# A change to a kernel

A Trainium2 kernel in raw Bass. Each change is traced through the code before it is run; then its result is given, and at the end why.

## The inputs

The reference program's inputs, by name, type and shape:

~~~text
x: int32 [8, 512]
L0_tok_W: float32 [8000, 192]
L0_attn_time_decay: float32 [192]
L0_attn_time_first: float32 [192]
L0_attn_time_mix_k: float32 [1, 1, 192]
L0_attn_time_mix_v: float32 [1, 1, 192]
L0_attn_time_mix_r: float32 [1, 1, 192]
L0_attn_Wk: float32 [192, 192]
L0_attn_Wv: float32 [192, 192]
L0_attn_Wr: float32 [192, 192]
L0_attn_Wo: float32 [192, 192]
L0_ffn_w_router: float32 [4, 192]
L0_ffn_gamma1: float32 [192]
L0_ffn_beta1: float32 [192]
L0_ffn_w1: float32 [1344, 192]
L0_ffn_b1: float32 [1344]
L0_ffn_w2: float32 [384, 960]
L0_ffn_b2: float32 [384]
L1_attn_ln1_w: float32 [192]
L1_attn_ln1_b: float32 [192]
L1_attn_ln2_w: float32 [192]
L1_attn_ln2_b: float32 [192]
L1_attn_in_proj_w: float32 [902, 192]
L1_attn_conv_w: float32 [512, 4]
L1_attn_conv_b: float32 [512]
L1_attn_dt_bias: float32 [6]
L1_attn_A_log: float32 [6]
L1_attn_D_skip: float32 [6]
L1_attn_ssm_norm_w: float32 [384]
L1_attn_out_proj_w: float32 [192, 384]
L1_attn_fc1_w: float32 [768, 192]
L1_attn_fc2_w: float32 [192, 384]
L1_ffn_Wr: float32 [192, 8]
L1_ffn_w1: float32 [8, 192, 768]
L1_ffn_w3: float32 [8, 192, 768]
L1_ffn_w2: float32 [8, 768, 192]
L1_ffn_s1: float32 [192, 768]
L1_ffn_s3: float32 [192, 768]
L1_ffn_s2: float32 [768, 192]
~~~

## The kernel

This version passes the check below. Parts that the changes do not touch are left out, as marked.

~~~python
from contextlib import ExitStack, contextmanager
import concourse.bass as bass
from concourse import mybir
ALU = mybir.AluOpType
ACT = mybir.ActivationFunctionType
F32 = mybir.dt.float32
BF16 = mybir.dt.bfloat16
I32 = mybir.dt.int32
AX_X = mybir.AxisListType.X
P = 128
C = 192
CH = C // 2
B, T = 8, 512
N = B * T
NB = N // P
J = T // P
# ... lines 17 to 56 left out
def setup_constants(kit):
    nc = kit.nc
    sb = tile_maker(nc, kit.ctx)
    kit.h = sb("h", [P, NB, C])
    kit.ident = sb("ident", [P, P])
    kit.ident16 = sb("ident16", [P, P], BF16)
    kit.minus_half = sb("minus_half", [P, 8])
    kit.passed = kit.pool_dma_sem("passed")
    made = kit.sem("const_made")
    with nc.Block() as block:
        @block.gpsimd
        def _(pool):
            pool.memset(kit.ident[:, :], 0.0).then_inc(made, 1)
            pool.memset(kit.ident16[:, :], 0.0).then_inc(made, 1)
            pool.memset(kit.minus_half[:, :], -0.5).then_inc(made, 1)
            pool.wait_ge(made, 3)
            for m in (kit.ident, kit.ident16):
                pool.affine_select(out=m[:, :], in_=m[:, :], compare_op=ALU.not_equal, fill=1.0, base=0,
                                   pattern=[[-1, P]], channel_multiplier=1).then_inc(made, 1)
            pool.wait_ge(made, 5)
def ln_stats(dve, src, stats, mv, var_eps, eps):
# ... lines 78 to 80 left out
    for j in range(J):
        dve.bn_aggr(mv[:, j, :], stats[:, j, :])
    dve.drain()
    return dve.tensor_scalar(var_eps[:, :], mv[:, :, 1], float(eps), None, ALU.add)
def ln_rstd(kit, pool, rstd, var_eps):
    return pool.tensor_tensor(rstd[:, :], var_eps[:, :], kit.minus_half[:, 0:J], ALU.pow)
def ln_apply(dve, out, src, mv, rstd):
    for j in range(J):
        last = dve.tensor_scalar(out[:, j, :], src[:, j, :], mv[:, j, 0:1], rstd[:, j:j + 1],
                                 ALU.subtract, ALU.mult)
    return last
# ... lines 92 to 96 left out
class MoeInputs:
    def __init__(self, sb):
# ... lines 99 to 106 left out
        self.mv = sb("c_mv", [P, J, 2])
# ... lines 108 to 124 left out
def embed_and_route(kit, a, x1, bands, dealt, moe, work, spare):
    nc = kit.nc
    R = B * EXPERTS0
    with kit.phase() as ctx:
        sb, ps = tile_maker(nc, ctx), psum_maker(nc, ctx)
        tokens = sb("tokens", [P, NB], I32)
        tok_f = sb("tok_f", [P, NB])
        in_vocab = sb("in_vocab", [P, NB])
        tok_tmp = sb("tok_tmp", [P, NB])
        row_of = sb("row_of", [P, NB], I32)
        stats = sb("stats", [P, 2, J, 6])
        mv = sb("mv", [P, 2, J, 2])
# ... lines 137 to 152 left out
        first = sb("first", [P, 3])
        mix = sb("mix", [P, 2, 3, 3])
        wm = sb("wm", [P, 3, 3, 2, C])
        wo = sb("wo", [P, 3, C])
        w_router = sb("w_router", [P, 2, EXPERTS0])
        x1T = sb("b_xT", [P, 2, 2, T])
        probs = sb("probs", [P, NB, EXPERTS0])
        peak = sb("peak", [P, NB])
        mass = sb("mass", [P, NB])
        bits = sb("bits", [P, 1], I32)
        cand = sb("b_cand", [P, 3], I32)
        next3 = sb("b_next3", [P, 3], I32)
        three = sb("b_three", [P, QUARTS, 3], I32)
        add = sb("b_add", [P, 1], I32)
        above = sb("b_above", [P, 1])
        reach = sb("b_reach", [P, 3])
        count3 = sb("b_count3", [P, 3])
        count = sb("count", [P, 1])
        room = sb("room", [P, 1])
        ps_w = ps("a_ps_w", [P, BANKS_A, T])
# ... lines 173 to 179 stand in the diff
        taken = qden[:, 1, 0:2 * P].rearrange("p (w t) -> p w t", w=2)
        ones, same, before = (away[:, 0, i * P:(i + 1) * P] for i in range(3))
        repeat = away[0:R, 1, 0:P]
        ps_s = ps_w[:, 0, 0:P]
        ps_b = ps_w[:, 1, 0:2 * J * R].rearrange("p (w j r) -> p w j r", w=2, j=J)
        ps_k = ps_w[:, 2, 0:8]
        ps_same = ps_w[:, 3, 0:P]
        (small_in, w_loaded, rows_ready, folded, zeroed, cleared, var_ready, rstd_ready, xn_ready, w_psum, w_read,
         met, gaps_ready, exps_ready, z_ready, out_psum, h_done, x1_ready, den_ready, logit_psum, logit_read) = kit.sems(
            "a_small_in a_w_loaded a_rows_ready a_folded a_zeroed a_cleared a_var_ready a_rstd_ready a_xn_ready a_w_psum "
            "a_w_read a_met a_gaps_ready a_exps_ready a_z_ready a_out_psum a_h_done a_x1_ready a_den_ready a_logit_psum "
            "a_logit_read")
        three_set, repeat_set, same_psum, same_ready, before_ready, counted, total_ready, ranked, offset_ready = kit.sems(
            "b_three_set b_repeat_set b_same_psum b_same_ready b_before_ready b_counted b_total_ready b_ranked b_offset_ready")
        shifted, exp_ready, probs_ready, score_psum, taken_ready, taken_psum = kit.sems(
            "b_shifted b_exp_ready b_probs_ready b_score_psum b_taken_ready b_taken_psum")
        moe_in, y_var, y_rstd, y_norm, y_scaled = kit.sems("a_moe_in a_y_var a_y_rstd a_y_norm a_y_scaled")
        rows_in = [kit.pool_dma_sem(f"a_rows_in{n}") for n in range(PAIRSEQ)]
        order = front_order()
        place = {key: n for n, key in enumerate(order)}
        block = ctx.enter_context(nc.Block())
        @block.sync
        def _(sp):
# ... lines 203 to 211 left out
            for e in range(E8):
                sp.dma_start(dealt[e * CAP:(e + 1) * CAP, :].rearrange("(p r) c -> p (r c)", p=P), zeros)\
# ... lines 214 to 222 left out
        def _(pool):
            def gather(p):
                for b in range(2 * J * p, 2 * J * (p + 1)):
                    pool.indirect_dma_start(
                        out=kit.h[:, b, :], out_offset=None, in_=a["emb"],
                        in_offset=bass.IndirectOffsetOnAxis(ap=row_of[:, b:b + 1], axis=0)
# ... lines 229 to 269 left out
        def _(dve):
            normed = [0]
            def norm_pair(p, into):
# ... lines 273 to 275 left out
                for u in range(2):
                    s = 2 * p + u
                    ln_stats(dve, kit.h[:, s * J:(s + 1) * J, :], stats[:, u], mv[:, u], var_eps[:, u], 1e-5)\
                        .then_inc(var_ready, 1)
                for u in range(2):
                    s = 2 * p + u
                    dve.wait_ge(rstd_ready, n + u + 1)
                    last = ln_apply(dve, into(u), kit.h[:, s * J:(s + 1) * J, :], mv[:, u], rstd[:, u])
# ... lines 284 to 289 left out
            def norm_sums(p):
                if p == 2:
                    dve.wait_ge(cleared, 16 * E8)
                norm_pair(p, lambda u: x1[:, (2 * p + u) * J:(2 * p + u + 1) * J, :]).then_inc(x1_ready, 1)
# ... lines 294 to 342 left out
            def add_rows(p):
                for u in range(2):
                    s = 2 * p + u
                    blocks = slice(s * J, (s + 1) * J)
                    dve.wait_ge(out_psum, s + 1)
                    dve.tensor_tensor(kit.h[:, blocks, :], kit.h[:, blocks, :], ps_rows[:, u * J:(u + 1) * J, 0:C],
# ... lines 349 to 356 left out
            dve.tensor_scalar(in_vocab[:, :], tok_f[:, :], float(VOCAB), None, ALU.is_lt)
            dve.tensor_scalar(tok_f[:, :], tok_f[:, :], 0.0, float(VOCAB), ALU.max, ALU.min)
            dve.drain()
            dve.tensor_tensor(in_vocab[:, :], in_vocab[:, :], tok_tmp[:, :], ALU.mult)
            dve.tensor_scalar(tok_f[:, :], tok_f[:, :], -float(VOCAB), None, ALU.add)
# ... lines 362 to 364 left out
            dve.tensor_scalar(row_of[:, :], tok_f[:, :], float(VOCAB), None, ALU.add).then_inc(rows_ready, 1)
            dve.memset(zeros, 0.0).then_inc(zeroed, 1)
# ... lines 367 to 383 left out
            for p in range(PAIRSEQ):
# ... lines 385 to 394 left out
                else:
                    ln_stats(dve, x1[:, 0:J, :], moe.stats, moe.mv, moe.var_eps, 1e-6).then_inc(y_var, 1)
                    dve.wait_ge(y_rstd, 1)
                    ln_apply(dve, moe.y[:, :, 0:C], x1[:, 0:J, :], moe.mv, moe.rstd).then_inc(y_norm, 1)
# ... lines 399 to 402 left out
            dve.tensor_copy(repeat.rearrange("p (j r) -> p j r", j=J),
                            kit.ident[0:R, 0:R].unsqueeze(1).broadcast_to([R, J, R])).then_inc(repeat_set, 1)
# ... lines 405 to 433 left out
            def two_bits(q):
                dve.wait_ge(total_ready, q + 1)
                dve.tensor_scalar(reach[:, :], ps_k[:, 4:7], float(CAP0), 0.0, ALU.is_ge, ALU.add, accum_out=above[:, :])
                dve.drain()
                dve.tensor_scalar(add[:, :], above[:, :], float(1 << (TOP_BIT - 1 - 2 * q)), None, ALU.mult)
# ... lines 439 to 452 left out
            dve.tensor_scalar(room[:, :], ps_k[:, 0:1], -1.0, float(CAP0), ALU.mult, ALU.add)
# ... lines 454 to 472 left out
        def _(pe):
# ... lines 474 to 478 left out
            def turned(p):
                pe.wait_ge(xn_ready, p + 1)
                for i in range(3):
                    dst = bank(("x", p, i))
                    for j in range(J):
                        last = pe.transpose(dst[:, j * P:(j + 1) * P], xn[:, j, i * P:(i + 1) * P], kit.ident[:, :])
# ... lines 485 to 534 left out
            def routed(p):
                pe.wait_ge(x1_ready, p + 1)
                for u in range(2):
                    for c in range(2):
                        n, rows = (P, slice(0, P)) if c == 0 else (C - P, slice(P, C))
                        dst = bank(("t", p, u, c))
                        for j in range(J):
                            last = pe.transpose(dst[0:n, j * P:(j + 1) * P], x1[:, (2 * p + u) * J + j, rows], kit.ident[:, :])
# ... lines 543 to 577 left out
            pe.transpose(ps_s, prob_rows[:, :, :, :].rearrange("p j b e -> p (j b e)"), kit.ident[:, :]).then_inc(score_psum, 1)
# ... lines 579 to 587 left out
            for w in range(2):
                last = pe.transpose(ps_b[:, w, :, :].rearrange("p j r -> p (j r)"), taken[:, w, :], kit.ident[:, :])
            last.then_inc(taken_psum, 1)
        @block.scalar
        def _(act):
# ... lines 593 to 595 left out
            def turned(p):
                if p > 1:
                    act.wait_ge(w_psum, place[("r", p - 2, 2)] + 1)
                for i in range(3):
                    act.activation(xT[:, p % 2, i, 1:T + 1], bank(("x", p, i)), ACT.Copy).then_inc(w_read, 1)
            def keys(p, i):
                if p > 0:
                    act.wait_ge(met, p)
                act.activation(kT[:, i, :], bank(("k", p, i)), ACT.Copy).then_inc(w_read, 1)
            def values(p, i):
                if p > 1:
                    act.wait_ge(z_ready, p - 1)
                act.activation(vT[:, p % 2, i, :], bank(("v", p, i)), ACT.Copy).then_inc(w_read, 1)
# ... lines 609 to 625 left out
            def routed(p):
                for u in range(2):
                    if p > 0:
                        act.wait_ge(logit_psum, 2 * (p - 1) + u + 1)
                    for c in range(2):
                        n = P if c == 0 else C - P
                        act.activation(x1T[0:n, u, c, :], bank(("t", p, u, c))[0:n, :], ACT.Copy).then_inc(w_read, 1)
# ... lines 633 to 671 left out
GS = 4 * J
LEAD = GS + 4
# ... lines 674 to 677 left out
def maxima_of(n):
    return [] if n in NO_MAXIMA else [LEAD + BETWEEN + n - sum(m < n for m in NO_MAXIMA)]
# ... lines 680 to 714 left out
def moe_attention_ffn(kit, a, x1, bands, moe, ssm, spread):
    nc = kit.nc
    with kit.phase() as ctx:
        sb, ps = tile_maker(nc, ctx), psum_maker(nc, ctx)
        gamma, beta, w1, w2_mlp, w2_att, b2 = moe.gamma, moe.beta, moe.w1, moe.w2_mlp, moe.w2_att, moe.b2
        stats, mv, var_eps, rstd, y = moe.stats, moe.mv, moe.var_eps, moe.rstd, moe.y
# ... lines 721 to 807 left out
        def _(pool):
            def finish_y(t):
                blocks = slice(t * J, (t + 1) * J)
# ... lines 811 to 818 left out
                for n, (lo, hi) in enumerate(BANDS):
                    pool.tensor_tensor(y[:, :, lo:hi], y[:, :, lo:hi], bc(bands[:, 0, blocks, n], hi - lo), ALU.mult)
                pool.tensor_copy(y[:, :, C], bands[:, 0, blocks, 0]).then_inc(y_ready, 1)
            def finish_h(t):
                blocks = slice(t * J, (t + 1) * J)
                pool.tensor_tensor(kit.h[:, blocks, :], kit.h[:, blocks, :], x1[:, blocks, :], ALU.add)
                pool.wait_ge(o_read, 2 * t + 2)
                for n, (lo, hi) in enumerate(BANDS):
                    pool.tensor_tensor(o[:, :, lo:hi], o[:, :, lo:hi], bc(bands[:, 1, blocks, n], hi - lo), ALU.mult)
                pool.drain()
                pool.tensor_tensor(kit.h[:, blocks, :], kit.h[:, blocks, :], o[:, :, :], ALU.add).then_inc(h_done, 1)
# ... lines 830 to 837 left out
            pool.tensor_tensor(last, last, x1[:, (B - 1) * J:B * J, :], ALU.add).then_inc(x_added, 1)
# ... lines 839 to 841 left out
        def _(dve):
            def norm_stats(t):
                blocks = slice(t * J, (t + 1) * J)
                dve.drain()
                ln_stats(dve, x1[:, blocks, :], stats, mv, var_eps, 1e-6).then_inc(var_ready, 1)
            def norm_apply(t):
                blocks = slice(t * J, (t + 1) * J)
                dve.wait_ge(rstd_ready, t)
                dve.wait_ge(w_psum, filled["y", t - 1, 1])
                ln_apply(dve, y[:, :, 0:C], x1[:, blocks, :], mv, rstd).then_inc(yn_ready, 1)
# ... lines 852 to 907 left out
            def between(t):
                for n in range(LEAD, LEAD + BETWEEN):
                    if n == LEAD + 2:
# ... lines 911 to 965 left out
            for n in range(LEAD + BETWEEN):
# ... lines 967 to 978 left out
            for k in range(2):
                o_copy(B - 1, k)
                two, blocks = slice(2 * k, 2 * k + 2), slice((B - 1) * J + 2 * k, (B - 1) * J + 2 * k + 2)
                for n, (lo, hi) in enumerate(BANDS):
                    dve.tensor_tensor(o[:, two, lo:hi], o[:, two, lo:hi], bc(bands[:, 1, blocks, n], hi - lo), ALU.mult)
# ... lines 984 to 986 left out
                dve.tensor_tensor(kit.h[:, blocks, :], kit.h[:, blocks, :], o[:, two, :], ALU.add)
        @block.tensor
        def _(pe):
# ... lines 990 to 992 left out
            def y_transpose(t, c):
# ... lines 994 to 996 left out
                for j in range(J):
                    last = pe.transpose(bank(key)[0:CH + c, j * P:(j + 1) * P], y[:, j, c * CH:(c + 1) * CH + c],
                                        kit.ident[:, :])
# ... lines 1000 to 1030 left out
            def max_transpose(t, g):
# ... lines 1032 to 1034 left out
                pe.transpose(bank(key)[0:4 * J, 0:P], neg_max[:, 4 * g:4 * g + 4, :], kit.ident[:, :])\
# ... lines 1036 to 1056 left out
            def att_transpose(t, g):
# ... lines 1058 to 1060 left out
                for j in range(J):
                    last = pe.transpose(bank(key)[:, j * P:(j + 1) * P], att[:, u, j * P:(j + 1) * P], kit.ident[:, :])
                last.then_inc(w_psum, 1)
            def xa_transpose(t, c):
# ... lines 1065 to 1067 left out
                for j in range(J):
                    last = pe.transpose(bank(key)[0:CH, j * P:(j + 1) * P], xa[:, j, c * CH:(c + 1) * CH],
                                        kit.ident[:, :])
# ... lines 1071 to 1088 left out
            def between(t):
                first = iter(range(LEAD, LEAD + BETWEEN))
# ... lines 1091 to 1150 left out
            for n in range(LEAD + BETWEEN):
# ... lines 1152 to 1166 left out
        def _(act):
            def y_copy(t, c):
                key = ("y", t, c)
                act.wait_ge(w_psum, filled[key])
                act.activation(yT[0:CH + c, c, :], bank(key)[0:CH + c, :], ACT.Copy).then_inc(w_by_act, 1)
# ... lines 1172 to 1175 left out
            def xa_copy(t, c):
                key = ("xa", t, c)
                act.wait_ge(w_psum, filled[key])
                act.activation(xaT[:, c, :], bank(key)[0:CH, :], ACT.Copy).then_inc(w_by_act, 1)
            def att_copy(t, g):
# ... lines 1181 to 1184 left out
                act.activation(att[:, (t * G3 + g) % 2, :], ps_a[:, :], ACT.Copy).then_inc(a_read, 1)
# ... lines 1186 to 1230 left out
        last, first = t >= 0, t + 1 < B
# ... lines 1232 to 1254 left out
class SsmInputs:
# ... lines 1256 to 1270 left out
    def norm_sums(self, dve, rows):
        for j in range(J):
            dve.bn_stats(self.stats1[:, j, :], rows[:, j, :])
# ... lines 1274 to 1282 left out
    def norm_rows(self, dve, rows, xm):
        for dst, k in ((self.y, 1), (xm, 0)):
            for j in range(J):
                dve.tensor_scalar(dst[:, j, 0:C], rows[:, j, :], self.mv1[:, j, 0:1], self.rstd1[:, k, j:j + 1],
# ... lines 1287 to 1294 left out
def state_space_block(kit, a, ssm):
    nc = kit.nc
    with kit.phase() as ctx:
# ... lines 1298 to 1354 left out
        (loaded, made, sel_ready, tables, picks, a_exp, w_scaled, w_psum, y_psum, c_moved, v1_ready, r1_ready, y_ready, abs_ready, e_ready, u_ready,
# ... lines 1356 to 1386 left out
        def _(pool):
# ... lines 1388 to 1390 left out
            def make():
                pool.memset(ones[:, :], 1.0).then_inc(made, 1)
                pool.memset(after16[:, :, :], 0.0).then_inc(made, 1)
                pool.wait_ge(made, 2)
                pool.affine_select(out=upto[:, :], in_=ones[:, :], compare_op=ALU.is_ge, fill=0.0, base=0,
                                   pattern=[[1, P]], channel_multiplier=-1).then_inc(made, 1)
                pool.affine_select(out=past[:, :], in_=ones[:, :], compare_op=ALU.is_ge, fill=0.0, base=-1,
                                   pattern=[[-1, P]], channel_multiplier=1).then_inc(made, 1)
                pool.affine_select(out=after16[:, :, :], in_=after16[:, :, :], compare_op=ALU.is_ge, fill=LOWEST_LOG,
                                   base=0, pattern=[[0, 4], [1, P]], channel_multiplier=-1).then_inc(made, 1)
# ... lines 1401 to 1421 left out
        def _(dve):
# ... lines 1423 to 1543 left out
            def apply_2(t):
                dve.wait_ge(r2_ready, t + 1)
                ln_apply(dve, y2[:, :, 0:C], x2, mv2, rstd2)
# ... lines 1547 to 1634 left out
        def _(pe):
# ... lines 1636 to 1642 left out
            def turn_rows(k, t, c):
# ... lines 1644 to 1650 left out
                for j in range(J):
                    last = pe.transpose(bank(key)[:, j * P:(j + 1) * P], src[:, j, c * P:(c + 1) * P], kit.ident[:, :])
# ... lines 1653 to 1659 left out
            def projections(*keys):
                for n, key in enumerate(keys):
# ... lines 1662 to 1671 left out
                    else:
                        w, col, rows = weights(key)
                        pe.matmul(bank(key), w[half, 1, col:col + P], rows[half, 1, :], start=True, stop=False)
                for key in keys:
# ... lines 1676 to 1679 left out
                    else:
                        w, col, rows = weights(key)
                        last = pe.matmul(bank(key), w[:, 0, col:col + P], rows[:, 0, :], start=False, stop=True)
                    last.then_inc(w_psum, 1)
            def running_sums(t):
                key = ("sums", t, 0)
                pe.wait_ge(log_ready, t + 1)
                if t == 0:
                    pe.wait_ge(made, 5)
# ... lines 1689 to 1719 left out
            def turn_x(t, j):
# ... lines 1721 to 1724 left out
                for m in range(KD):
                    last = pe.transpose(bank(key)[:, m * P:(m + 1) * P], conv[:, t % 2, m, j * P:(j + 1) * P],
                                        kit.ident[:, :])
                last.then_inc(w_psum, 1)
            def turn_b(t):
                key = ("bt", t, 0)
                free(key)
                for j in range(J):
                    last = pe.transpose(bank(key)[:, j * DS:(j + 1) * DS], conv[0:DS, t % 2, 3, j * P:(j + 1) * P],
                                        kit.ident[0:DS, 0:DS])
# ... lines 1735 to 1777 left out
            def turn_gated(t, j):
# ... lines 1779 to 1782 left out
                for m in range(KD):
                    last = pe.transpose(bank(key)[:, m * P:(m + 1) * P], yy[:, m, j * P:(j + 1) * P], kit.ident[:, :])
# ... lines 1785 to 1850 left out
        def _(act):
# ... lines 1852 to 1857 left out
            def x_copy(t, i):
# ... lines 1859 to 1864 left out
                act.activation(xin[:, m, TAPS - 1:], bank(key), ACT.Copy)
# ... lines 1866 to 1904 left out
            def cb_copy(t):
# ... lines 1906 to 1909 left out
                act.activation(cb[:, :, :].rearrange("p j n -> p (j n)"), bank(key), ACT.Copy).then_inc(by_act["cb"], 1)
            def b_copy(t):
                key = ("bt", t, 0)
                act.wait_ge(w_psum, place[key] + 1)
                act.activation(b_tm[:, :, :].rearrange("p j n -> p (j n)"), bank(key)[:, 0:J * DS], ACT.Copy)\
# ... lines 1915 to 1954 left out
                    for m in range(KD):
                        gate_silu(t, m)
                if t + 2 < B:
                    affine("y", t + 2, 0)
                    affine("y", t + 2, 1)
            act.activation(neg_a[:, :], neg_a[:, :], ACT.Exp).then_inc(a_exp, 1)
            affine("y", 0, 0)
            affine("y", 0, 1)
            act.wait_ge(sel_ready, 1)
            act.activation(unpick[:, :, :], bc(sel[:, :], P), ACT.Copy, scale=-1.0).then_inc(tables, 1)
            act.activation(pick_half[:, :, :], bc(sel[:, :], HP), ACT.Copy).then_inc(tables, 1)
            for t in range(-1, B):
                turn(t)
E8 = 8
INNER = 4 * C
IT = INNER // P
CAP = 1280
SLOTS = E8 * CAP
NOWHERE = float(1 << 20)
LO = P // E8
# ... lines 1975 to 1981 stand in the diff
TILES = E8 * CHUNKS
IP = IT // 2
FR = IT + 2
def past(eng, sem, n):
    if n > 0:
        eng.wait_ge(sem, n)
def experts_tower(kit, a, dealt, out, out_rows):
    nc = kit.nc
    with kit.phase() as ctx:
        sb, ps = tile_maker(nc, ctx), psum_maker(nc, ctx)
        V = [P, NB, E8]
        x1 = sb("e_x1", [P, NB, CX])
        xT = sb("e_xT", [P, B, 2, T])
        wr = sb("wr", [P, 2, E8])
        s13 = sb("e_s13", [P, 3, INNER])
        s2 = sb("e_s2", [P, IT, C])
        stats = sb("e_stats", [P, 2, J, 6])
        mv = sb("e_mv", [P, 2, J, 2])
        var_eps = sb("e_var_eps", [P, 2, J])
        rstd = sb("e_rstd", [P, 2, J])
        gate = sb("e_gate", [P, 2, T])
        f = sb("e_f", [P, FR, T])
        tag = sb("r_tag", [P, NB], I32)
        weight = sb("weight", [P, 2, NB])
        slot = sb("slot", [P, 2, NB], I32)
# ... lines 2007 to 2010 left out
        peak = sb("r_peak", [P, 2, NB])
        mass = sb("r_mass", [P, NB])
        slot_f = sb("slot_f", [P, 2, NB])
        rows = sb("r_rows", [P, 2, P])
# ... lines 2015 to 2020 left out
        before = sb("before", [P, P])
# ... lines 2022 to 2029 left out
        add = sb("r_add", [P, 1], I32)
# ... lines 2031 to 2038 left out
        xe = sb("m_x", [P, 2, CB, CX])
        xeT = sb("m_xT", [P, 2, 2, CT])
        w_of = sb("m_w_of", [P, 2, CB])
        row_of = sb("m_row_of", [P, 2, CB], I32)
# ... lines 2043 to 2047 left out
        ps_t = ps_ts[:, 0, :].rearrange("p (c n) -> p c n", c=2)
# ... lines 2049 to 2052 left out
        fe = f[:, :, :].rearrange("p m n -> p (m n)")[:, 0:2 * IT * CT].rearrange("p (k m n) -> p k m n", k=2, m=IT)
        gate_e = gate[:, :, :].rearrange("p b (k n) -> p b k n", k=2)
        ps_te = ps_ts[:, 0, :].rearrange("p (c n) -> p c n", c=2)
# ... lines 2056 to 2058 left out
        wr_in, s_in, var_ready, rstd_ready, xn_ready, dup_ready, xT_psum, xT_ready, logit_psum = kit.sems(
            "e_wr_in e_s_in e_var_ready e_rstd_ready e_xn_ready e_dup_ready e_xT_psum e_xT_ready e_logit_psum")
        g_psum, g_ready, u_psum, f_ready, o_psum, h_done, out_set = kit.sems(
            "e_g_psum e_g_ready e_u_psum e_f_ready e_o_psum e_h_done e_out_set")
        made, made_f, same_psum, same_ready, before_ready, shifted, exp_ready = kit.sems(
            "r_made r_made_f r_same_psum r_same_ready r_before_ready r_shifted r_exp_ready")
        score_ready, rows_psum, counted, total_ready, more_counted, more_total, slots_ready, slots_psum = kit.sems(
            "r_score_ready r_rows_psum r_counted r_total_ready r_more_counted r_more_total r_slots_ready r_slots_psum")
        slot_ready, w1_ready = kit.sems("r_slot_ready r_w1_ready")
        scattered = kit.pool_dma_sem("s_scattered")
        w_in = [kit.sem(f"m_w_in{u}") for u in range(2)]
        x_in = [kit.sem(f"m_x_in{k}") for k in range(2)]
        stored = kit.pool_dma_sem("m_stored")
        meta_ready, xeT_psum, xeT_ready, ge_psum, ge_ready, ue_psum, fe_ready, oe_psum, oe_ready, oe_free = kit.sems(
            "m_meta_ready m_xT_psum m_xT_ready m_g_psum m_g_ready m_u_psum m_f_ready m_o_psum m_o_ready m_o_free")
        block = ctx.enter_context(nc.Block())
        @block.sync
        def _(sp):
            def load_expert(e):
                for dst, src in ((w13e, a["w13e"]), (w2e, a["w2e"])):
                    sp.dma_start(dst[:, e % 2], src[e]).then_inc(w_in[e % 2], 16)
            sp.dma_start(wr[:, :, :], a["wr"]).then_inc(wr_in, 16)
            for dst, src in ((s13[:, :, :], a["s13"]), (s2[:, :, :], a["s2"])):
                sp.dma_start(dst, src).then_inc(s_in, 16)
# ... lines 2083 to 2089 stand in the diff
                sp.dma_start(out[:, blocks, :], kit.h[:, blocks, :]).then_inc(out_set, 16)
            for n in range(1, TILES):
# ... lines 2092 to 2099 stand in the diff
        @block.gpsimd
        def _(pool):
            def root(s):
                pool.wait_ge(var_ready, s + 1)
                past(pool, xn_ready, s - 1)
                ln_rstd(kit, pool, rstd[:, s % 2, :], var_eps[:, s % 2, :]).then_inc(rstd_ready, 1)
            root(0)
            pool.memset(hotT[:, :], 0.0).then_inc(made, 1)
            for e in range(E8):
                pool.memset(order[:, e:e + 1], float(E8 - e))
            root(1)
            pool.wait_ge(made, 1)
            pool.affine_select(out=hotT[:, :].rearrange("e (b f) -> e b f", f=E8),
                               in_=hotT[:, :].rearrange("e (b f) -> e b f", f=E8), compare_op=ALU.not_equal,
                               fill=1.0, base=0, pattern=[[0, LO], [-1, E8]], channel_multiplier=1)
            pool.memset(ones[:, :], 1.0)
            pool.iota(first_i[:, :], pattern=[[0, 1]], base=-1, channel_multiplier=CAP).then_inc(made, 1)
            root(2)
            for q in range(QUARTS):
                for n in range(3):
                    last = pool.memset(three[:, q, n:n + 1], (n + 1) << (TOP_BIT - 1 - 2 * q))
                if q == 7:
                    root(3)
            last.then_inc(made, 1)
            root(4)
# ... lines 2125 to 2131 stand in the diff
                               pattern=[[1, P]], channel_multiplier=-1).then_inc(before_ready, 1)
            root(7)
            pool.wait_ge(made, 5)
            pool.wait_ge(dup_ready, B)
            pool.wait_ge(slot_ready, 1)
# ... lines 2137 to 2158 stand in the diff
                if n + 1 < TILES:
                    meta(n + 1)
                if n == 0:
                    pool.wait_ge(out_set, B * 16)
                pool.wait_ge(meta_ready, n + 1)
                pool.wait_ge(oe_ready, n + 1)
                kit.apart(pool)
                for r in range(CB):
                    pool.indirect_dma_start(
                        out=out_rows, out_offset=bass.IndirectOffsetOnAxis(ap=row_of[:, n % 2, r:r + 1], axis=0),
                        in_=o[:, n % 2, r, :], in_offset=None, bounds_check=N - 1, oob_is_err=False,
                        compute_op=ALU.add).then_inc(stored, 16)
                pool.wait_ge(stored, (n + 1) * CB * 16)
                pool.sem_inc(oe_free, 1)
        @block.vector
        def _(dve):
            def norm_stats(s):
                dve.drain()
                ln_stats(dve, kit.h[:, s * J:(s + 1) * J, :], stats[:, s % 2], mv[:, s % 2], var_eps[:, s % 2], 1e-5)\
# ... lines 2178 to 2184 stand in the diff
                dve.wait_ge(g_ready, q + 1)
                dve.wait_ge(u_psum, q + 1)
                if m >= 2:
                    past(dve, o_psum, s)
                dve.tensor_tensor(f[:, q % FR, :], ps_u[:, q % 2, :], gate[:, q % 2, :], ALU.mult).then_inc(f_ready, 1)
            def residual(s):
                dve.wait_ge(o_psum, s + 1)
                blocks = slice(s * J, (s + 1) * J)
                dve.tensor_tensor(kit.h[:, blocks, :], kit.h[:, blocks, :], rows_of(ps_o)[:, :, 0:C], ALU.add)\
                   .then_inc(h_done, 1)
            norm_stats(0)
            norm_stats(1)
            norm_apply(0)
            for s in range(1, B):
                if s + 1 < B:
                    norm_stats(s + 1)
                norm_apply(s)
                hidden(s - 1)
                if s == 2:
                    dve.wait_ge(made, 2)
# ... lines 2205 to 2230 left out
                dve.tensor_reduce(mass[:, :], mark8[:, :, :], AX_X, ALU.max)
                dve.drain()
                dve.tensor_tensor(hot[k][:, :, :], mark8[:, :, :], bc(mass[:, :], E8), ALU.is_equal)
                dve.drain()
            dve.wait_ge(made, 3)
            best(0, probs)
            dve.scalar_tensor_tensor(out=probs2[:, :, :], in0=hot[0][:, :, :], scalar=-4.0, in1=probs[:, :, :],
                                     op0=ALU.mult, op1=ALU.add)
            residual(0)
            dve.drain()
            best(1, probs2)
            hidden(8)
            dve.tensor_tensor(mass[:, :], peak[:, 0, :], peak[:, 1, :], ALU.add)
            dve.drain()
            dve.tensor_scalar(mass[:, :], mass[:, :], 1e-9, None, ALU.max)
            dve.drain()
            dve.reciprocal(mass[:, :], mass[:, :])
            dve.drain()
            dve.tensor_tensor(weight[:, :, :], peak[:, :, :], mass[:, :].unsqueeze(1).broadcast_to([P, 2, NB]), ALU.mult)
            dve.drain()
# ... lines 2251 to 2257 stand in the diff
            dve.drain()
            dve.scalar_tensor_tensor(out=score[:, :, :], in0=rank8[:, :, :], scalar=-1.0, in1=score[:, :, :],
                                     op0=ALU.add, op1=ALU.add).then_inc(score_ready, 1)
            dve.memset(bits[:, :], 0)
            dve.tensor_copy(cand[:, :], three[:, 0, :])
            dve.wait_ge(rows_psum, 1)
            dve.tensor_copy(rows[:, :, :], ps_r)
            dve.drain()
            flat = rows[:, :, :].rearrange("p a b -> p (a b)")
            mark_flat = mark[:, :, :].rearrange("p a b -> p (a b)")
            def count_three(q):
                for n in range(3):
                    last = dve.tensor_scalar(mark3[:, n, :], flat, cand[:, n:n + 1].bitcast(F32), 0.0, ALU.is_ge, ALU.add,
                                             accum_out=count3[:, n:n + 1])
                last.then_inc(counted, 1)
                if q + 1 < QUARTS:
                    dve.tensor_tensor(next3[:, :], three[:, q + 1, :], bits[:, :].broadcast_to([P, 3]), ALU.bitwise_or)
            def two_bits(q):
                dve.wait_ge(total_ready, q + 1)
                dve.tensor_scalar(reach[:, :], ps_k[:, 4:7], float(CAP), 0.0, ALU.is_ge, ALU.add, accum_out=above[:, :])
                dve.drain()
                dve.tensor_scalar(add[:, :], above[:, :], float(1 << (TOP_BIT - 1 - 2 * q)), None, ALU.mult)
# ... lines 2280 to 2305 left out
            dve.tensor_scalar(tie[:, :, :], rows[:, :, :], kth, None, ALU.is_equal)
# ... lines 2307 to 2309 left out
            dve.tensor_scalar(room[:, :], ps_k[:, 1:2], -1.0, float(CAP), ALU.mult, ALU.add)
# ... lines 2311 to 2344 left out
                dve.wait_ge(ue_psum, q + 1)
                dve.tensor_tensor(fe[:, n % 2, 2 * i:2 * i + 2, :], ps_ue[i], gate_e[:, q % 2], ALU.mult)\
                   .then_inc(fe_ready, 1)
            def weighted(n):
                dve.wait_ge(oe_psum, n + 1)
                dve.wait_ge(meta_ready, n + 1)
                past(dve, oe_free, n - 1)
                for r in range(CB):
                    last = dve.tensor_scalar(o[:, n % 2, r, :], ps_oe[:, r, 0:C], w_of[:, n % 2, r:r + 1], None,
                                             ALU.mult)
                last.then_inc(oe_ready, 1)
            for n in range(TILES):
                for i in range(IP):
                    times_gate(n, i)
                if n > 0:
                    weighted(n - 1)
            weighted(TILES - 1)
        @block.tensor
        def _(pe):
            def turned(s, half):
                pe.wait_ge(dup_ready, s + 1)
# ... lines 2366 to 2373 stand in the diff
                for j in range(J):
                    n, here = (s * J + j) * E8, slice(j * P, (j + 1) * P)
                    pe.matmul(ps_l[:, n:n + E8], xT[:, s, 0, here], wr[:, 0, :], start=True, stop=False)
                    last = pe.matmul(ps_l[:, n:n + E8], xT[:, s, 1, here], wr[:, 1, :], start=False, stop=True)
                last.then_inc(logit_psum, 1)
            def main(q):
                s, here = q // IT, slice(q % IT * P, (q % IT + 1) * P)
                past(pe, g_ready, q - 1)
                pe.matmul(ps_g[:, q % 2, :], s13[:, 0, here], xT[:, s, 0, :], start=True, stop=False)
                past(pe, f_ready, q - 1)
                pe.matmul(ps_u[:, q % 2, :], s13[:, 1, here], xT[:, s, 0, :], start=True, stop=False)
            def rest(q):
                s, here = q // IT, slice(q % IT * P, (q % IT + 1) * P)
                pe.matmul(ps_g[:, q % 2, :], s13[0:HALF, 2, here], xT[0:HALF, s, 1, :], start=False, stop=True)\
                  .then_inc(g_psum, 1)
                pe.matmul(ps_u[:, q % 2, :], s13[HALF:P, 2, here], xT[HALF:P, s, 1, :], start=False, stop=True)\
                  .then_inc(u_psum, 1)
            def pair(q):
                main(q)
                rest(q)
# ... lines 2394 to 2451 left out
            for hi in range(2):
                last = pe.transpose(ps_r[:, hi, :], score[:, hi * LO:(hi + 1) * LO, :].rearrange("p b e -> p (b e)"),
                                    kit.ident[:, :])
# ... lines 2455 to 2469 left out
                output(2, j)
                total(11 + j)
            pair(20)
            pe.wait_ge(before_ready, 1)
            offsets(1)
            pair(21)
            offsets(2)
            pair(22)
            pe.wait_ge(slots_ready, 1)
            for hi in range(2):
                last = pe.transpose(ps_r[:, hi, :], rank[:, hi, :], kit.ident[:, :])
            last.then_inc(slots_psum, 1)
            pair(23)
            for q in range(24, B * IT):
                if q % 2 == 0:
                    pair(q)
                else:
                    pair_from_rest(q)
                if q % IT == 1:
                    outputs_free(q // IT - 1)
# ... lines 2490 to 2500 stand in the diff
            def row_halves(n):
                u, b = n // CHUNKS % 2, n % 2
                if n % CHUNKS == 0:
                    pe.wait_ge(w_in[u], (n // CHUNKS // 2 + 1) * 32)
                pe.wait_ge(xeT_ready, n + 1)
                past(pe, ge_ready, n * IP)
                past(pe, fe_ready, n * IP)
                for m in range(IT):
                    i, k = m // 2, m % 2
                    pe.matmul(ps_ge[i][:, k, :], w13e[0:HALF, u, 2, part(m)], xeT[0:HALF, b, 1, :],
                              start=k == 0, stop=False, skip_group_check=True)
                    pe.matmul(ps_ue[i][:, k, :], w13e[HALF:P, u, 2, part(m)], xeT[HALF:P, b, 1, :],
                              start=k == 0, stop=False, skip_group_check=True)
            def whole_rows(n, i):
                u, b = n // CHUNKS % 2, n % 2
                for dst, w, done in ((ps_ge[i], 0, ge_psum), (ps_ue[i], 1, ue_psum)):
                    for k in range(2):
                        last = pe.matmul(dst[:, k, :], w13e[:, u, w, part(2 * i + k)], xeT[:, b, 0, :], start=False,
                                         stop=k == 1, skip_group_check=True)
                    last.then_inc(done, 1)
# ... lines 2521 to 2525 left out
                    for m in range(IT):
                        last = pe.matmul(ps_oe[:, r, 0:C], fe[:, b, m, r * P:(r + 1) * P], w2e[:, u, m, :],
                                         start=m == 0, stop=m == IT - 1)
                last.then_inc(oe_psum, 1)
            turned_rows(0)
            outputs_free(B - 1)
            for j in range(J):
                output(B - 1, j)
            pe.wait_ge(h_done, B)
            for n in range(TILES):
                row_halves(n)
                for i in range(IP):
                    whole_rows(n, i)
                if n + 1 < TILES:
                    turned_rows(n + 1)
                if n > 0:
                    outputs(n - 1)
            outputs(TILES - 1)
        @block.scalar
        def _(act):
# ... lines 2546 to 2552 stand in the diff
            def gated(q):
                act.wait_ge(g_psum, q + 1)
                past(act, f_ready, q - 1)
                act.activation(gate[:, q % 2, :], ps_g[:, q % 2, :], ACT.Silu).then_inc(g_ready, 1)
            widened(0)
            x_copy(0, 0)
            x_copy(0, 1)
            for q in range(7):
                widened(q + 1)
                x_copy(q + 1, 0)
                gated(q)
                x_copy(q + 1, 1)
            gated(7)
            act.wait_ge(shifted, 1)
            act.activation(probs[:, :, :], probs[:, :, :], ACT.Exp).then_inc(exp_ready, 1)
            for q in range(8, B * IT):
                gated(q)
            def rows_copy(n):
                act.wait_ge(xeT_psum, n + 1)
                act.activation(xeT[:, n % 2], ps_te, ACT.Copy).then_inc(xeT_ready, 1)
            def gated_pair(n, i):
                q = n * IP + i
                act.wait_ge(ge_psum, q + 1)
                if q < 2:
                    act.wait_ge(f_ready, B * IT)
                past(act, fe_ready, q - 1)
                act.activation(gate_e[:, q % 2], ps_ge[i], ACT.Silu).then_inc(ge_ready, 1)
            rows_copy(0)
            for n in range(TILES):
                for i in range(IP):
                    gated_pair(n, i)
                if n + 1 < TILES:
                    rows_copy(n + 1)
def store_output(kit, out):
    nc = kit.nc
    stored = kit.sem("stored")
    with nc.Block() as block:
        @block.sync
        def _(sp):
            sp.dma_start(out, kit.h[:, :, :]).then_inc(stored, 16)
            sp.wait_ge(stored, 16)
# ... lines 2594 to 2600 stand in the diff
        setup_constants(kit)
        if PHASES > 1:
            ssm = SsmInputs(tile_maker(nc, ctx))
            with ExitStack() as layer:
                sb = tile_maker(nc, layer)
                x1 = sb("x1", [P, NB, C])
                bands = sb("bands", [P, 2, NB, EXPERTS0])
                moe = MoeInputs(sb)
                embed_and_route(kit, a, x1, bands, dealt, moe, ssm.xm, ssm.w_in)
                moe_attention_ffn(kit, a, x1, bands, moe, ssm, spread)
        if PHASES > 2:
            state_space_block(kit, a, ssm)
        if PHASES > 3:
            experts_tower(kit, a, dealt, out, out_rows)
        else:
            store_output(kit, out)
def lay_out(i):
    import numpy as np
    def rows(w):
        w = np.asarray(w)
        return np.ascontiguousarray(w.reshape(2, CH, w.shape[1]).transpose(1, 0, 2))
# ... lines 2622 to 2631 left out
    w1 = np.zeros((CH + 1, 2, MLP + 3 * C), np.float32)
    w1[0:CH] = rows(np.asarray(i["L0_ffn_w1"]).T)
# ... lines 2634 to 2638 left out
    return {
        "x": np.ascontiguousarray(np.asarray(i["x"]).reshape(NB, P).T),
        "emb": np.concatenate([i["L0_tok_W"], np.zeros((1, C), np.float32)]),
# ... lines 2642 to 2646 left out
        "w_router": np.concatenate([np.asarray(i["L0_ffn_w_router"]).T, np.zeros((2 * P - C, EXPERTS0), np.float32)])
# ... lines 2648 to 2665 left out
        "wr": np.concatenate([i["L1_ffn_Wr"], np.zeros((2 * P - C, E8), np.float32)]).reshape(2, P, E8).transpose(1, 0, 2),
# ... lines 2667 to 2672 left out
def kernel(**inputs):
# ... lines 2674 to 2678 left out
    aps = {n[3:]: nc.dram_tensor(n, v.shape, mybir.dt.from_np(v.dtype), kind="ExternalInput").ap()
           for n, v in arrays.items()}
    out = nc.dram_tensor("out", (N, C), F32, kind="ExternalOutput").ap()
# ... lines 2682 to 2684 left out
~~~

## The check

Each version is built for the chip and then run in the instruction-level simulator with its race detector on. The run must end, and the outputs must be finite and agree with the reference within bounds. A version can fail by a data race, a semaphore race, a deadlock, NaN or inf, wrong values, a read of memory that it has not written, or a refusal by the build. The simulator fills memory that was never written with NaN and refuses most reads of bytes that still belong to an earlier tile. The race detector takes semaphore waits and drains, with what follows from them, as order. Queue order serves between TensorE's matmuls and transposes, except in the row-tile case below; on another engine it does not order a compute instruction's write after an earlier compute instruction's read, whatever the distance. It also counts as data races, when nothing orders them, two engines on one PSUM bank and 32-partition quadrant, reads included; two matmuls from different row tiles of one tiling mode into one bank and quadrant; and two Pool instructions in which different Q7 cores both read or both write the same 16 partitions, the cores being counted from each operand's start partition. A wait on an engine's compute instruction covers its earlier compute instructions. Most reads of SBUF or PSUM bytes last written under another tensor's name are refused, padding included.

## Change 1, to the kernel above

~~~diff
--- before.py
+++ after.py
@@ -173,7 +173,7 @@
         ps_o = ps("a_ps_o", [P, 4, T])
         w_raw = vT[:, :, :, :].rearrange("p u i t -> p (u i t)")[:, 0:9 * C].rearrange("p (g o n) -> p g o n", g=3, o=3)
         prob_rows = fresh[:, 0, 0:J * B * EXPERTS0].rearrange("p (j b e) -> p j b e", j=J, b=B)
-        zeros = x1[:, :, :].rearrange("p b c -> p (b c)")[:, NB * C - CAP * CX // P:]
+        zeros = x1[:, :, :].rearrange("p b c -> p (b c)")[:, NB * C - CAP * CD // P:]
         ps_rows = ps_o[:, :, :].rearrange("p a (b n) -> p (a b) n", b=2)
         score, mark, tie, tie_rank = (pnum[:, 0, i * P:(i + 1) * P] for i in range(4))
         mark3 = pnum[:, 1, 0:3 * P].rearrange("p (n t) -> p n t", n=3)
@@ -1975,7 +1975,9 @@
 HALF = P // 2
 CW = C + HALF
 HIDDEN_AT = {0: 10, 1: 11, 2: 12, 3: 13, 7: 14, 8: 15, 9: 16, 10: 17, 11: 18, 12: 19}
-CX = CW + 2
+LEAD = 2
+CD = LEAD + C
+CX = LEAD + CW
 CB = 2
 CT = CB * P
 CHUNKS = CAP // CT
@@ -2083,7 +2085,11 @@
             for e in range(2):
                 load_expert(e)
             sp.wait_ge(scattered, 2 * NB * 16)
-            sp.dma_start(xe[:, 0], dealt[0:CT, :].rearrange("(b p) c -> p b c", p=P)).then_inc(x_in[0], 16)
+            def load_rows(n):
+                rows = dealt[n * CT:(n + 1) * CT, :].rearrange("(b p) c -> p b c", p=P)
+                sp.dma_start(xe[:, n % 2, :, 0:CD], rows).then_inc(x_in[n % 2], 16)
+                sp.dma_start(xe[:, n % 2, :, CD:CX], rows[:, :, LEAD + P:CD]).then_inc(x_in[n % 2], 16)
+            load_rows(0)
             for s in range(B):
                 blocks = slice(s * J, (s + 1) * J)
                 sp.wait_ge(h_done, s + 1)
@@ -2092,8 +2098,7 @@
                 e, k = n // CHUNKS, n % CHUNKS
                 past(sp, xeT_psum, n - 1)
                 past(sp, meta_ready, n - 1)
-                sp.dma_start(xe[:, n % 2], dealt[n * CT:(n + 1) * CT, :].rearrange("(b p) c -> p b c", p=P))\
-                  .then_inc(x_in[n % 2], 16)
+                load_rows(n)
                 if k == 1 and 1 <= e < E8 - 1:
                     sp.wait_ge(oe_psum, e * CHUNKS)
                     load_expert(e + 1)
@@ -2125,7 +2130,7 @@
             pool.iota(tag[:, :], pattern=[[-P, NB]], base=N, channel_multiplier=-1).then_inc(made, 1)
             root(5)
             pool.wait_ge(made, 4)
-            pool.tensor_copy(x1[:, :, CW + 1], tag[:, :]).then_inc(made, 1)
+            pool.tensor_copy(x1[:, :, 1], tag[:, :]).then_inc(made, 1)
             root(6)
             pool.wait_ge(same_ready, 1)
             pool.affine_select(out=before[:, :], in_=same[:, :], compare_op=ALU.is_gt, fill=0.0, base=0,
@@ -2137,22 +2142,22 @@
             kit.apart(pool)
             for k in range(2):
                 if k == 1:
-                    pool.tensor_copy(x1[:, :, CW], weight[:, 1, :]).then_inc(w1_ready, 1)
+                    pool.tensor_copy(x1[:, :, 0], weight[:, 1, :]).then_inc(w1_ready, 1)
                     pool.wait_ge(w1_ready, 1)
                     kit.apart(pool)
                 for b in range(NB):
                     pool.indirect_dma_start(
                         out=dealt, out_offset=bass.IndirectOffsetOnAxis(ap=slot[:, k, b:b + 1], axis=0),
-                        in_=x1[:, b, :], in_offset=None, bounds_check=SLOTS - 1, oob_is_err=False
+                        in_=x1[:, b, 0:CD], in_offset=None, bounds_check=SLOTS - 1, oob_is_err=False
                     ).then_inc(scattered, 16)
-                    if (b + 1) % 4 == 0:
+                    if (b + 1) % 16 == 0:
                         pool.wait_ge(scattered, (k * NB + b + 1) * 16)
             pool.wait_ge(scattered, 2 * NB * 16)
             def meta(n):
-                pool.wait_ge(x_in[n % 2], (n // 2 + 1) * 16)
+                pool.wait_ge(x_in[n % 2], (n // 2 + 1) * 32)
                 past(pool, oe_ready, n - 1)
-                pool.tensor_copy(w_of[:, n % 2, :], xe[:, n % 2, :, CW])
-                pool.tensor_scalar(row_of[:, n % 2, :], xe[:, n % 2, :, CW + 1], -1.0, float(N), ALU.mult, ALU.add)\
+                pool.tensor_copy(w_of[:, n % 2, :], xe[:, n % 2, :, 0])
+                pool.tensor_scalar(row_of[:, n % 2, :], xe[:, n % 2, :, 1], -1.0, float(N), ALU.mult, ALU.add)\
                     .then_inc(meta_ready, 1)
             meta(0)
             for n in range(TILES):
@@ -2178,7 +2183,7 @@
                     .then_inc(var_ready, 1)
             def norm_apply(s):
                 dve.wait_ge(rstd_ready, s + 1)
-                ln_apply(dve, x1[:, s * J:(s + 1) * J, 0:C], kit.h[:, s * J:(s + 1) * J, :], mv[:, s % 2],
+                ln_apply(dve, x1[:, s * J:(s + 1) * J, LEAD:CD], kit.h[:, s * J:(s + 1) * J, :], mv[:, s % 2],
                          rstd[:, s % 2]).then_inc(xn_ready, 1)
             def hidden(q):
                 s, m = q // IT, q % IT
@@ -2251,7 +2256,7 @@
             dve.tensor_tensor(score[:, :, :], hot[0][:, :, :], bc(weight[:, 0, :], E8), ALU.mult)
             dve.tensor_tensor(mark8[:, :, :], hot[1][:, :, :], bc(weight[:, 1, :], E8), ALU.mult)
             dve.tensor_tensor(rank8[:, :, :], hot[0][:, :, :], hot[1][:, :, :], ALU.add)
-            dve.tensor_copy(x1[:, :, CW], weight[:, 0, :])
+            dve.tensor_copy(x1[:, :, 0], weight[:, 0, :])
             hidden(9)
             dve.drain()
             dve.tensor_tensor(score[:, :, :], score[:, :, :], mark8[:, :, :], ALU.add)
@@ -2366,8 +2371,8 @@
                 past(pe, xT_ready, 2 * s + half)
                 for r in range(2):
                     b = s * J + half * 2 + r
-                    pe.transpose(ps_t[:, 0, r * P:(r + 1) * P], x1[:, b, 0:P], kit.ident[:, :])
-                    last = pe.transpose(ps_t[:, 1, r * P:(r + 1) * P], x1[:, b, P:CW], kit.ident[:, :])
+                    pe.transpose(ps_t[:, 0, r * P:(r + 1) * P], x1[:, b, LEAD:LEAD + P], kit.ident[:, :])
+                    last = pe.transpose(ps_t[:, 1, r * P:(r + 1) * P], x1[:, b, LEAD + P:CX], kit.ident[:, :])
                 last.then_inc(xT_psum, 1)
             def router(s):
                 pe.wait_ge(xT_ready, 2 * s + 2)
@@ -2490,11 +2495,11 @@
                     for j in range(J):
                         output(q // IT - 1, j)
             def turned_rows(n):
-                pe.wait_ge(x_in[n % 2], (n // 2 + 1) * 16)
+                pe.wait_ge(x_in[n % 2], (n // 2 + 1) * 32)
                 past(pe, xeT_ready, n)
                 for r in range(CB):
-                    pe.transpose(ps_te[:, 0, r * P:(r + 1) * P], xe[:, n % 2, r, 0:P], kit.ident[:, :])
-                    last = pe.transpose(ps_te[:, 1, r * P:(r + 1) * P], xe[:, n % 2, r, P:CW], kit.ident[:, :])
+                    pe.transpose(ps_te[:, 0, r * P:(r + 1) * P], xe[:, n % 2, r, LEAD:LEAD + P], kit.ident[:, :])
+                    last = pe.transpose(ps_te[:, 1, r * P:(r + 1) * P], xe[:, n % 2, r, LEAD + P:CX], kit.ident[:, :])
                 last.then_inc(xeT_psum, 1)
             def part(m):
                 return slice(m * P, (m + 1) * P)
@@ -2546,7 +2551,7 @@
             def widened(s):
                 blocks = slice(s * J, (s + 1) * J)
                 act.wait_ge(xn_ready, s + 1)
-                act.activation(x1[:, blocks, C:CW], x1[:, blocks, P:C], ACT.Copy).then_inc(dup_ready, 1)
+                act.activation(x1[:, blocks, CD:CX], x1[:, blocks, LEAD + P:CD], ACT.Copy).then_inc(dup_ready, 1)
             def x_copy(s, half):
                 act.wait_ge(xT_psum, 2 * s + half + 1)
                 act.activation(xT[:, s, :, half * 2 * P:(half + 1) * 2 * P], ps_t, ACT.Copy).then_inc(xT_ready, 1)
@@ -2594,7 +2599,7 @@
 PHASES = 4
 def lm_tower(nc, a, out_rows):
     out = out_rows.rearrange("(b p) c -> p b c", p=P)
-    dealt = nc.dram_tensor("dealt", (SLOTS, CX), F32, kind="Internal").ap()
+    dealt = nc.dram_tensor("dealt", (SLOTS, CD), F32, kind="Internal").ap()
     spread = nc.dram_tensor("spread", (G3, P, 3, T), BF16, kind="Internal").ap()
     with ExitStack() as ctx:
         kit = Kit(nc, ctx)
~~~

### Trace

1. The hunks in order.
 - `zeros` view: CX becomes CD in the length.
 - Constants: new `LEAD = 2`, `CD = LEAD + C`, `CX = LEAD + CW`.
 - sync: `load_rows(n)` issues two DMAs into `xe`, each adding 16 to `x_in[n % 2]`; it serves tile 0 and the tile loop.
 - Pool: the tag goes to `x1` column 1 and weight 1 to column 0. Scatter rows are `0:CD`, with a wait every 16 blocks instead of 4. `meta` waits for multiples of 32 and reads columns 0 and 1.
 - DVE: `norm_apply` writes `LEAD:CD`, and weight 0 goes to column 0.
 - PE: `turned` and `turned_rows` shift by LEAD; the latter waits for multiples of 32.
 - ACT: `widened` writes `CD:CX` from `LEAD + P:CD`.
 - DRAM `dealt` becomes (SLOTS, CD).

2. Sizes. C = 192, HALF = 64, CW = 256, so CD = 194 and CX = 258. The old CX was CW + 2 = 258, so `e_x1` and `m_x` keep their shape and no SBUF space is added.

3. Does `zeros` still fill `dealt`? One expert has 1280 rows of 194 = 248320 elements, which is 1940 per partition. `CAP * CD // P` = 1940. The view starts at 6144 - 1940 = 4204, inside block 21. `norm_sums(2)` waits `cleared` for 16 * E8 before it writes blocks 16 and up, and pairs 0 and 1 write only blocks 0 to 15. The fill is whole and its source is protected.

4. Column bookkeeping in the tower. `norm_apply` writes 2:194, 192 columns matching `kit.h`. `widened` reads 130:194 and writes 194:258, 64 on both sides. `turned` transposes 2:130 and 130:258, each 128 wide: the second holds columns 128 to 191 of the features, then the duplicate, as the row halves of `s13` need. Columns 0 and 1 lie outside both transposes, so the late writes of weight and tag do not touch what TensorE reads.

5. Does the scatter read finished columns? Pool waits `made` at 5, `dup_ready` at B and `slot_ready`. The DVE copy to column 0 precedes the slot computation on that engine, and a wait on a later DVE instruction covers it. For k = 1, column 0 is overwritten: the k = 0 loop waits at b = 15 for 256 and at b = 31 for 512, so all 32 scatters have landed. Then `w1_ready` is awaited before the second round. At k = 1 the waits are 768 and 1024. Every target is the sum of all issued increments, so no partial count is used.

6. `load_rows`. Tile 0 puts 194 columns into `xe[:, 0, :, 0:194]` and `rows[:, :, 130:194]` into 194:258. The destinations are disjoint. Both increments go to `x_in[0]`: tile 0 brings 32, tile 2 brings 64. Waits are `(n // 2 + 1) * 32`: n = 0 gives 32, n = 1 gives 32 on the other semaphore, n = 2 gives 64, and the last, n = 39 (CHUNKS = 5, TILES = 40), gives 640. The Trainium skill's DMA page warns that two transfers in flight on one semaphore can fill each other's count; here only their full sum is awaited. Does tile 2 start before tile 0 was consumed? `past(sp, xeT_psum, n - 1)` and `past(sp, meta_ready, n - 1)` at n = 2 require one each, and both consumers have then passed their 32. This suspicion closes.

7. New names. CD is used nowhere else in the printed code. Is LEAD new? The module already has `GS = 4 * J` and `LEAD = GS + 4`, so LEAD = 16 + 4 = 20, placed before `maxima_of`. The diff adds a second module-level `LEAD = 2` in the later constants. Both are globals of one file. Python looks a global up when a function body runs, and all phases are traced from `lm_tower`, after the module has been loaded. Every function that names LEAD therefore sees 2.

8. Users of the old LEAD: `maxima_of(n)` returns `[LEAD + BETWEEN + n - sum(m < n for m in NO_MAXIMA)]`; DVE `between(t)` loops `range(LEAD, LEAD + BETWEEN)` with a case at `LEAD + 2`; the DVE prologue runs `range(LEAD + BETWEEN)`; PE `between(t)` takes `iter(range(LEAD, LEAD + BETWEEN))`, and the PE prologue runs `range(LEAD + BETWEEN)`. Any module-level value computed directly from LEAD before the new line kept 20.

9. Effect by hand. Before: the prologue handles units 0 to 19 + BETWEEN, `between` handles 20 to 19 + BETWEEN, and `maxima_of(0)` continues at 20 + BETWEEN (if 0 is not skipped). After: the prologue handles 0 to 1 + BETWEEN, `between` handles 2 to 1 + BETWEEN, and `maxima_of(0)` gives 2 + BETWEEN. Since `maxima_of` is an offset over an unchanged range of steps, its last index falls by 18. The highest 18 indices, more than one group of GS = 16, are then never produced by that path, and earlier ones come at least 18 steps later than the schedule provides.

10. Does something need those units at the old place? `max_transpose(t, g)` transposes `neg_max[:, 4 * g:4 * g + 4, :]`, filled from a group's units; its wait line is left out, as are BETWEEN and the bodies of the loops. A group of 16 was complete in the old prologue, since 20 + BETWEEN exceeds 16; with LEAD 2 it is complete there only if BETWEEN is at least 14. PE is in order. If a group transpose sits ahead of the score matmuls that feed its own missing maxima, it waits for DVE, DVE waits for those matmuls, and they stand behind the transpose. That shape is an endless wait.

11. Other endings. A schedule table lacking a key would stop the trace with a Python error, counted as a build refusal. A wait already satisfied would let unwritten `neg_max` be read. Both depend on left-out lines. Passing would need the two-tile pipeline to be independent of the value of LEAD.

12. Weighing. The tower's relayout closes on every printed line: widths, semaphore totals and the scatter's waits agree. The fault is the reused global, which shrinks the first layer's lead from 20 to 2 on every schedule, long before the tower runs. The forecast is a deadlock in `moe_attention_ffn`, between PE's group step and DVE's missing maxima, with a refusal during the build as the main alternative.

Verdict before the run: it deadlocks (chance of passing: 4 in 100).

### Result

The version deadlocked.

~~~text
DeadlockException: Deadlock detected!
simulate(): machine quiescent with 25 timeline(s) still parked — deadlock:
  core 0 I-1982: parked on SemWait { wait: SyncWait { sync_type: semaphore, id: 162, ant_name: Some("c_mxT_ready"), wait_mode: sem_ge_imm, wait_value: Some(1), wait_reg: None }, receive_overhead_ns: 0 }
  core 0 I-2407: parked on SemWait { wait: SyncWait { sync_type: semaphore, id: 151, ant_name: Some("c_var_ready"), wait_mode: sem_ge_imm, wait_value: Some(2), wait_reg: None }, receive_overhead_ns: 35 }
  core 0 I-2613: parked on SemWait { wait: SyncWait { sync_type: semaphore, id: 159, ant_name: Some("c_m_psum"), wait_mode: sem_ge_imm, wait_value: Some(11), wait_reg: None }, receive_overhead_ns: 7 }
  core 0 I-4229: parked on SemWait { wait: SyncWait { sync_type: semaphore, id: 170, ant_name: Some("c_max_placed0"), wait_mode: sem_ge_imm, wait_value: Some(16), wait_reg: None }, receive_overhead_ns: 29 }
[cut]
~~~

## Trying a fix

Steps 7 to 10 found it: the second `LEAD = 2` rebinds the global of the first layer's schedule. The parked waits on `c_max_placed0` (16), `c_m_psum` (11) and `c_var_ready` (2) belong there; the message is cut. A separate tower name restores 20.

~~~diff
--- before.py
+++ after.py
@@ -1976,7 +1976,7 @@
 CW = C + HALF
 HIDDEN_AT = {0: 10, 1: 11, 2: 12, 3: 13, 7: 14, 8: 15, 9: 16, 10: 17, 11: 18, 12: 19}
-LEAD = 2
-CD = LEAD + C
-CX = LEAD + CW
+META_COLS = 2
+CD = META_COLS + C
+CX = META_COLS + CW
 CB = 2
 CT = CB * P
@@ -2089,5 +2089,5 @@
                 rows = dealt[n * CT:(n + 1) * CT, :].rearrange("(b p) c -> p b c", p=P)
                 sp.dma_start(xe[:, n % 2, :, 0:CD], rows).then_inc(x_in[n % 2], 16)
-                sp.dma_start(xe[:, n % 2, :, CD:CX], rows[:, :, LEAD + P:CD]).then_inc(x_in[n % 2], 16)
+                sp.dma_start(xe[:, n % 2, :, CD:CX], rows[:, :, META_COLS + P:CD]).then_inc(x_in[n % 2], 16)
             load_rows(0)
             for s in range(B):
@@ -2184,5 +2184,5 @@
             def norm_apply(s):
                 dve.wait_ge(rstd_ready, s + 1)
-                ln_apply(dve, x1[:, s * J:(s + 1) * J, LEAD:CD], kit.h[:, s * J:(s + 1) * J, :], mv[:, s % 2],
+                ln_apply(dve, x1[:, s * J:(s + 1) * J, META_COLS:CD], kit.h[:, s * J:(s + 1) * J, :], mv[:, s % 2],
                          rstd[:, s % 2]).then_inc(xn_ready, 1)
             def hidden(q):
@@ -2372,6 +2372,6 @@
                 for r in range(2):
                     b = s * J + half * 2 + r
-                    pe.transpose(ps_t[:, 0, r * P:(r + 1) * P], x1[:, b, LEAD:LEAD + P], kit.ident[:, :])
-                    last = pe.transpose(ps_t[:, 1, r * P:(r + 1) * P], x1[:, b, LEAD + P:CX], kit.ident[:, :])
+                    pe.transpose(ps_t[:, 0, r * P:(r + 1) * P], x1[:, b, META_COLS:META_COLS + P], kit.ident[:, :])
+                    last = pe.transpose(ps_t[:, 1, r * P:(r + 1) * P], x1[:, b, META_COLS + P:CX], kit.ident[:, :])
                 last.then_inc(xT_psum, 1)
             def router(s):
@@ -2499,6 +2499,6 @@
                 past(pe, xeT_ready, n)
                 for r in range(CB):
-                    pe.transpose(ps_te[:, 0, r * P:(r + 1) * P], xe[:, n % 2, r, LEAD:LEAD + P], kit.ident[:, :])
-                    last = pe.transpose(ps_te[:, 1, r * P:(r + 1) * P], xe[:, n % 2, r, LEAD + P:CX], kit.ident[:, :])
+                    pe.transpose(ps_te[:, 0, r * P:(r + 1) * P], xe[:, n % 2, r, META_COLS:META_COLS + P], kit.ident[:, :])
+                    last = pe.transpose(ps_te[:, 1, r * P:(r + 1) * P], xe[:, n % 2, r, META_COLS + P:CX], kit.ident[:, :])
                 last.then_inc(xeT_psum, 1)
             def part(m):
@@ -2552,5 +2552,5 @@
                 blocks = slice(s * J, (s + 1) * J)
                 act.wait_ge(xn_ready, s + 1)
-                act.activation(x1[:, blocks, CD:CX], x1[:, blocks, LEAD + P:CD], ACT.Copy).then_inc(dup_ready, 1)
+                act.activation(x1[:, blocks, CD:CX], x1[:, blocks, META_COLS + P:CD], ACT.Copy).then_inc(dup_ready, 1)
             def x_copy(s, half):
                 act.wait_ge(xT_psum, 2 * s + half + 1)
~~~

`LEAD` stays 20 for every function of the first layer, so its schedule is again the passing one. All tower slices keep the values 2, 194 and 258 under `META_COLS`, and no size or semaphore count moves. The remaining risk is a fault in the new tower layout that the deadlock hid, such as the 16 scatters in flight or the paired loads on `x_in`. The printed totals agree, so a pass is likely. Chance of passing: 88 in 100.

The patched version passed the check.

The pass confirms that giving the width of the two leading columns (weight and tag) its own name ends the deadlock. Every hunk of the relayout stays, and no wait is added, so the patch cures the fault and gives nothing up. The message also prints a fourth parked wait, on `c_mxT_ready` (1). That these waits "belong there" was read from the `c_` prefix, since the lines that create them are left out; likely, not shown. No relayout hunk ran alone, and the patched version was not run on a chip.

## Why change 1 failed

The rule comes from Python and the module's layout: one global has one value at a time, the last assignment wins, and a function body looks it up when it runs. Before the change `LEAD = GS + 4` was the only printed assignment, so every function traced from `lm_tower` saw 20. Which two steps close the cycle of waits is likely at most, since BETWEEN and the loop bodies are left out. The semaphore waits are part of the program, so a chip would hang as well; not run.

The trace in hindsight. The forecast of a deadlock was right; the cycle that steps 10 and 12 name is not shown by the message. Step 7 decided it by finding the reused global, and step 8 listed its printed users. Step 10 rested on left-out lines for the cycle, and the "never produced" indices of step 9 rested on an unseen range of steps. The result settles the doubt of step 11: neither a build refusal nor an unwritten read came first. The wait for 16 may count something other than the maxima of one group, so it does not confirm the incomplete group of step 10. The clean findings of steps 3 to 6 on the relayout agree with the pass of the patched version in the simulator.

To carry over. When a change adds a module-level constant, search the whole file for that name: functions traced later read the last assignment, even those written above it.
